# Edge placement in the segmented scatter: spare planes instead of a bounds check, segment base folded into the running counts, and the same-block mask moved from VectorE to PSUM accumulation plus ScalarE

A Trainium2 kernel in raw Bass, reviewed for correctness before it was run.

## The reference

~~~python
import numpy as np
import jax
import jax.numpy as jnp
def _softmax(x, axis=-1):
    return jax.nn.softmax(x, axis=axis)
def _gelu(x):
    return jax.nn.gelu(x, approximate=True)
def _silu(x):
    return jax.nn.silu(x)
def _sigmoid(x):
    return jax.nn.sigmoid(x)
def _layernorm(x, axis=-1, eps=1e-05):
    m = jnp.mean(x, axis=axis, keepdims=True)
    v = jnp.var(x, axis=axis, keepdims=True)
    return (x - m) / jnp.sqrt(v + eps)
def _scatter_add(tgt, idx, src, axis=0):
    return tgt.at[idx].add(src)
def _segment_sum(src, seg, n):
    return jax.ops.segment_sum(src, seg, n)
kernel_name = 'mk_gnn_preln_d1_gnn_r8_4d08a3'
def setup_inputs(seed: int=0):
    np.random.seed(seed)
    _w = jnp.asarray
    def _rec_inputs():
        import jax
        import jax.numpy as jnp
        _gk = jax.random.key(seed)
        x = -0.000202 + 1 * jax.random.normal(jax.random.fold_in(_gk, 1), (12500, 64), jnp.float32)
        src = jax.random.randint(jax.random.fold_in(_gk, 2), (400000,), 0, 12500, jnp.int32)
        dst = jax.random.randint(jax.random.fold_in(_gk, 3), (400000,), 0, 12500, jnp.int32)
        _o = jnp.argsort(dst, stable=True)
        src = src[_o]
        dst = dst[_o]
        edge_attr_32 = -5.16925e-05 + 1.00005 * jax.random.normal(jax.random.fold_in(_gk, 12), (400000, 32), jnp.float32)
        return (x, src, dst, edge_attr_32)
    x, src, dst, edge_attr_32 = _rec_inputs()
    def _L0_gnn_setup():
        import jax, jax.numpy as jnp
        import numpy as np
        N_NODES = 12500
        N_EDGES = 400000
        EDGE_OUT = 32
        HID = 128
        NODE_OUT = 64
        N_GRAPHS = 16
        key = jax.random.key(seed)
        ks = jax.random.split(key, 9)
        x = jax.random.normal(ks[0], (N_NODES, 64), dtype=jnp.float32)
        edge_index = jax.random.randint(ks[1], (2, N_EDGES), 0, N_NODES, dtype=jnp.int64)
        edge_attr = jax.random.normal(ks[2], (N_EDGES, EDGE_OUT), dtype=jnp.float32)
        u = jax.random.normal(ks[3], (N_GRAPHS, 1), dtype=jnp.float32)
        batch = jnp.sort(jax.random.randint(ks[4], (N_NODES,), 0, N_GRAPHS, dtype=jnp.int64))
        d_in = 3 * EDGE_OUT + 1
        W1 = jax.random.normal(ks[5], (d_in, HID), dtype=jnp.float32) / np.sqrt(d_in)
        b1 = jnp.zeros((HID,), dtype=jnp.float32)
        W2 = jax.random.normal(ks[6], (HID, NODE_OUT), dtype=jnp.float32) / np.sqrt(HID)
        b2 = jnp.zeros((NODE_OUT,), dtype=jnp.float32)
        return {'x': x, 'edge_index': edge_index, 'edge_attr': edge_attr, 'u': u, 'batch': batch, 'W1': W1, 'b1': b1, 'W2': W2, 'b2': b2}
    _L0_gnn_all = _L0_gnn_setup()
    _L0_gnn_in = {k: v for k, v in _L0_gnn_all.items() if k in ('u', 'W1', 'b1', 'W2', 'b2')}
    del _L0_gnn_all
    return {'x': x, 'src': src, 'dst': dst, 'edge_attr_32': edge_attr_32, 'L0_gnn_u': _L0_gnn_in['u'], 'L0_gnn_W1': _L0_gnn_in['W1'], 'L0_gnn_b1': _L0_gnn_in['b1'], 'L0_gnn_W2': _L0_gnn_in['W2'], 'L0_gnn_b2': _L0_gnn_in['b2']}
def reference(x, src, dst, edge_attr_32, L0_gnn_u, L0_gnn_W1, L0_gnn_b1, L0_gnn_W2, L0_gnn_b2):
    import jax
    import jax.numpy as jnp
    def _L0_gnn_ref(x, edge_index, edge_attr, u, batch, W1, b1, W2, b2):
        import jax, jax.numpy as jnp
        import numpy as np
        N_NODES = 12500
        N_EDGES = 400000
        EDGE_OUT = 32
        HID = 128
        NODE_OUT = 64
        N_GRAPHS = 16
        N = x.shape[0]
        row = edge_index[0]
        seg_sum = jax.ops.segment_sum(edge_attr, row, num_segments=N)
        seg_max = jax.ops.segment_max(edge_attr, row, num_segments=N)
        cnt = jax.ops.segment_sum(jnp.ones((edge_attr.shape[0], 1), edge_attr.dtype), row, num_segments=N)
        seg_mean = seg_sum / jnp.maximum(cnt, 1.0)
        seg_max = jnp.where(cnt > 0, seg_max, 0.0)
        h = jnp.concatenate([seg_sum, seg_max, seg_mean, u[batch]], axis=1)
        h = jax.nn.relu(h @ W1 + b1)
        return h @ W2 + b2
    edge_index = jnp.stack([src, dst])
    batch0 = jnp.zeros((12500,), jnp.int32)
    h = jnp.maximum(_layernorm(x, axis=-1), 0.0)
    x = x + _L0_gnn_ref(h, edge_index, edge_attr_32, L0_gnn_u, batch0, L0_gnn_W1, L0_gnn_b1, L0_gnn_W2, L0_gnn_b2)
    return x
_drawn_inputs = setup_inputs
def setup_inputs(seed=0):
    import zlib
    import numpy as np
    out = dict(_drawn_inputs(seed))
    spreads = {'L0_gnn_b1': (0.0, 0.289), 'L0_gnn_b2': (0.0, 0.1)}
    factors = {'L0_gnn_u': 3.002}
    for name, (base, spread) in spreads.items():
        noise = np.random.default_rng([zlib.crc32(name.encode()), seed]).standard_normal(out[name].shape)
        drawn = base * np.exp(spread * noise) if base else spread * noise
        out[name] = jnp.asarray(drawn.astype(out[name].dtype))
    for name, factor in factors.items():
        out[name] = (out[name] * factor).astype(out[name].dtype)
    return out
~~~

## The kernel before

This version passed the check below.

Parts that the change does not touch are left out, as marked.

~~~python
from contextlib import ExitStack
import numpy as np
import concourse.bass as bass
from concourse import mybir
FP32 = mybir.dt.float32
BF16 = mybir.dt.bfloat16
I32 = mybir.dt.int32
ALU = mybir.AluOpType
ACT = mybir.ActivationFunctionType
AXIS_X = mybir.AxisListType.X
FLT_MAX = float(np.finfo(np.float32).max)
SEGMENTS = [(4, 8, 1), (13, 14, 1), (57, 36, 3), (24, 18, 2), (17, 15, 1), (10, 12, 1)]
BLOCKS = 98
PLANE = 128 * BLOCKS
BASE = [sum(s[1] for s in SEGMENTS[:k]) for k in range(len(SEGMENTS) + 1)]
FILLS = 6
FILL_CHUNKS = 17
PLANES = BASE[1] + FILLS * FILL_CHUNKS
assert BASE[-1] <= PLANES
def build(nc, x, src, edge_attr, u, w1, b1, w2, b2, out, rows):
    P = 128
    EDGES, FEAT = edge_attr.shape
    NODES, NODE_OUT = x.shape
    HID = w1.shape[1]
    assert -(-NODES // P) == BLOCKS
    TILES = EDGES // P
    GROUP = 5
    GROUPS = 5
    CHUNK = GROUP * GROUPS
    CHUNKS = TILES // CHUNK
    assert EDGES == P * CHUNK * CHUNKS
    G_ALL = CHUNKS * GROUPS
    SLOTS = 7
    COLS = SLOTS * FEAT
    ROUNDS = BLOCKS // (2 * SLOTS)
    HALVES = 2 * ROUNDS
    assert ROUNDS * 2 * SLOTS == BLOCKS
    CAT = 3 * FEAT
    FULL_P = NODES // BLOCKS
    REST = NODES - FULL_P * BLOCKS
    BANK_COLS = 512
    LEAD = 3
    SP_LEAD = 1
    LAG_OUT = 4
    EARLY, MIDDLE, REMAIN = 3 * FILLS, 8 * FILLS, 6 * FILLS
    SEGS = len(SEGMENTS)
    LAST = SEGS - 1
# ... lines 48 to 56 left out
    DEPTH = max(depth)
    RANKS = max(ranks)
    def levels(n):
# ... lines 60 to 63 left out
        return out_levels
    pair_base = [ROUNDS * sum(parts[:s]) for s in range(SEGS)]
    PAIRS = ROUNDS * sum(parts)
    last_steps = 4 + len(levels(depth[LAST]))
    pair_steps = [6 + d for d in depth[:LAST]] + [2 * last_steps]
    step_base = [sum(ROUNDS * parts[j] * pair_steps[j] for j in range(s)) for s in range(SEGS + 1)]
    STEPS = step_base[SEGS]
    HALF_LAST = depth[LAST] // 2
    assert HALF_LAST * 2 == depth[LAST]
    src_view = src.rearrange("(p t) -> p t", p=P)
    edge_view = edge_attr.rearrange("(p t) f -> p (t f)", p=P)
    ctx = ExitStack()
    with ctx:
        def sb(name, shape, dt):
            return ctx.enter_context(nc.sbuf_tensor(name, shape, dt))
        def ps(name, shape, dt):
            return ctx.enter_context(nc.psum_tensor(name, shape, dt))
        def sem(name):
            return ctx.enter_context(nc.semaphore(name))
        iota_i = sb("iota_i", [P, P], I32)
        iota_b = sb("iota_b", [P, P], BF16)
        iota_f = sb("iota_f", [P, RANKS], FP32)
        before_f = sb("before_f", [P, P], FP32)
        before_b = sb("before_b", [P, P], BF16)
        ident_f = sb("ident_f", [P, P], FP32)
        ident_b = sb("ident_b", [P, P], BF16)
        FILL = PLANE * FEAT // P // 2
        zeros = sb("zeros", [P, FILL], FP32)
        win = sb("win", [P, 2, DEPTH, COLS], FP32)
        raised = sb("raised", [P, 2, DEPTH, COLS], FP32)
        src_i = win[:, 0, :, :].rearrange("p r n -> p (r n)")[:, 0:TILES].bitcast(I32)
        owner = raised[:, 0, :, :].rearrange("p r n -> p (r n)")[:, 0:TILES]
        src_f = sb("src_f", [P, TILES], FP32)
        owner_2 = sb("owner_2", [P, TILES, 2], BF16)
        block_2 = sb("block_2", [P, TILES, 2], BF16)
        run_sum = sb("run_sum", [P, BLOCKS, FEAT], FP32)
        run_max = sb("run_max", [P, BLOCKS, FEAT], FP32)
        x_sb = sb("x_sb", [P, BLOCKS * NODE_OUT], FP32)
        hot_block = sb("hot_block", [P, CHUNK, BLOCKS], BF16)
        hot_owner = sb("hot_owner", [P, CHUNK, P], BF16)
        lent = sb("lent", [P, 2, GROUPS, GROUP * P], BF16)
        hot_block_t = lent[0:BLOCKS, 0, :, :]
        earlier = lent[:, 1, :, :]
        start_sb = sb("start_sb", [BLOCKS, GROUP, P], BF16)
        picked = sb("picked", [P, GROUP, P], BF16)
        rank_f = sb("rank_f", [P, CHUNK], FP32)
        rank_c = sb("rank_c", [P, CHUNK], FP32)
        position = sb("position", [P, CHUNK], I32)
        edges = sb("edges", [P, GROUPS, GROUP * FEAT], FP32)
        shift = sb("shift", [BLOCKS, SEGS, P], FP32)
        shift_all = sb("shift_all", [P, 1], FP32)
        seg_count = sb("seg_count", [BLOCKS, P], FP32)
        left_t = sb("left_t", [P, BLOCKS], FP32)
        left_sum = sb("left_sum", [P, BLOCKS], FP32)
        most_s = sb("most_s", [P, 1], FP32)
# ... lines 119 to 135 left out
        LATE = 4
# ... lines 137 to 202 left out
        PLACE_BANK = [0, 1, 0, 1, 0]
        PLACE_USER = [1, 3, 2, 2, 2]
        LAG_TRANSPOSE, LAG_SAME, LAG_EARLIER, LAG_PLACE = 1, 2, 3, 4
        BANK_TILES = BANK_COLS // P
        SPANS = [(0, 4), (4, SLOTS)]
# ... lines 208 to 211 left out
        X_SPANS = [(0, FULL_P // 16 * 16), (FULL_P // 16 * 16, FULL_P)]
# ... lines 213 to 216 left out
        OUT_SEMS = [out_sems[k][HALVES - 1] for k in range(LATE)]
        def place_slot(j):
            return place_ps[:, PLACE_BANK[j] * BANK_COLS:PLACE_BANK[j] * BANK_COLS + P]
        def has(n, lag):
            return n is None or lag <= n < G_ALL + lag
        def placed_segment(n, s):
# ... lines 223 to 256 left out
        def _(sp):
            end = end_register(sp, "sp_end")
            sp.dma_start(src_i, src_view).then_inc(src_loaded, 16)
            def fill(plane, done):
                sp.dma_start(rows[bass.ds(plane * PLANE, PLANE), :].rearrange("(p k b) f -> p k (b f)", p=P, k=2),
                             zeros[:, :].unsqueeze(1).to_broadcast([P, 2, FILL])).then_inc(done, 16)
            def load_group(c, at, k):
                sp.dma_start(edges[:, k, :], edge_view[:, bass.ds((at * CHUNK + k * GROUP) * FEAT, GROUP * FEAT)])\
# ... lines 265 to 273 left out
            sp.dma_start(b1_sb[:, :], b1.rearrange("(h o) -> h o", o=1)).then_inc(weights_loaded, 16)
            sp.dma_start(u_sb[:, :], u[0:1, :].to_broadcast([HID, 1])).then_inc(weights_loaded, 16)
            sp.dma_start(w2_sb[:, :], w2[:, :]).then_inc(weights_loaded, 16)
            sp.dma_start(b2_sb[:, :], b2.rearrange("(o n) -> o n", o=1).to_broadcast([P, NODE_OUT]))\
                .then_inc(weights_loaded, 16)
            sp.wait_ge(const_made, 1)
            with sp.Fori(0, end) as q:
                def load_x():
# ... lines 282 to 334 left out
                    if f < HALVES:
                        load_last(f)
                    if f >= LAG_OUT + 2:
                        store(f - LAG_OUT - 2)
                for k in range(LATE):
                    sp.wait_ge(out_written[k], q * OUT_SEMS[k] + OUT_SEMS[k])
                sp.sem_inc(pass_seen, 1)
                end_pass(sp, q, end)
        @block.gpsimd
        def _(pool):
            end = end_register(pool, "pool_end")
            nc.gpsimd.memset(zeros[:, :], 0.0).then_inc(const_made, 1)
            nc.gpsimd.memset(before_f[:, :], 1.0).then_inc(const_made, 1)
            nc.gpsimd.memset(ident_f[:, :], 0.0).then_inc(const_made, 1)
            nc.gpsimd.iota(iota_i[:, :], pattern=[[1, P]], base=0, channel_multiplier=0).then_inc(const_made, 1)
            pool.wait_ge(const_made, 4)
            nc.gpsimd.affine_select(out=before_f[:, :], in_=before_f[:, :], compare_op=ALU.is_gt, fill=0.0,
                                    base=0, pattern=[[1, P]], channel_multiplier=-1).then_inc(const_made, 1)
            nc.gpsimd.affine_select(out=ident_f[:, :], in_=ident_f[:, :], compare_op=ALU.not_equal, fill=1.0,
                                    base=0, pattern=[[1, P]], channel_multiplier=-1).then_inc(const_made, 1)
            for s in range(SEGS):
                nc.gpsimd.memset(shift[:, s, :], 0.0).then_inc(const_made, 1)
            nc.gpsimd.memset(run_sum[:, :, :], 0.0)
            nc.gpsimd.memset(run_max[:, :, :], -FLT_MAX).then_inc(results_cleared, 1)
            with pool.Fori(0, end) as q:
                for s in range(SEGS):
                    if s == 0:
                        pool.wait_ge(first_filled, q * (ranks[0] * 16) + ranks[0] * 16)
                    if s == 1:
                        pool.wait_ge(early_filled, q * (EARLY * 16) + EARLY * 16)
                    if s == 2:
                        pool.wait_ge(middle_filled, q * (MIDDLE * 16) + MIDDLE * 16)
                    if s == 3:
                        pool.wait_ge(late_filled, q * (REMAIN * 16) + REMAIN * 16)
                    pool.sem_inc(group_begun, 1)
                    with pool.Fori(first[s], first[s + 1]) as at:
                        c = q * CHUNKS + at
                        for k in range(GROUPS):
                            pool.wait_ge(position_ready, c * GROUPS + (k + 1))
                            pool.wait_ge(edges_loaded[k], c * 16 + 16)
                            pool.sem_inc(group_begun, 1)
                            for j in range(GROUP):
                                t = k * GROUP + j
                                nc.gpsimd.indirect_dma_start(
                                    out=rows[:, :],
                                    out_offset=bass.IndirectOffsetOnAxis(ap=position[:, t:t + 1], axis=0),
                                    in_=edges[:, k, j * FEAT:(j + 1) * FEAT], in_offset=None,
                                    bounds_check=(BASE[s] + ranks[s]) * PLANE - 1, oob_is_err=False)\
                                    .then_inc(edges_sent[k], 16)
                end_pass(pool, q, end)
        @block.tensor
        def _(pe):
            end = end_register(pe, "pe_end")
            pe.wait_ge(const_cast, 4)
            pe.wait_ge(const_made, 6 + SEGS)
            pe.sem_inc(unit_summed, 2)
            with pe.Fori(0, end) as q:
                def transpose_tile(m, slot, j, begin):
                    if j == 0:
                        pe.wait_ge(hot_ready, m + 1)
                        if not begin:
                            pe.wait_ge(hot_copied, m)
                    last = nc.tensor.transpose(hot_t_ps[0:BLOCKS, j * P:(j + 1) * P],
                                               hot_block[:, slot * GROUP + j, :], ident_b[:, :])
                    if j == GROUP - 1:
                        last.then_inc(hot_transposed, 1)
                def match_tile(m, slot, j, begin):
                    if j == 0:
                        pe.wait_ge(hot_copied, m + 1)
                    if j in (0, BANK_TILES) and not begin:
                        pe.wait_ge(earlier_ready, m * 2 - (1 if j == 0 else 0))
                    hot = hot_block_t[:, slot, j * P:(j + 1) * P]
                    last = nc.tensor.matmul(same_ps[:, j * P:(j + 1) * P], hot, hot, start=True, stop=True)
                    if j in (BANK_TILES - 1, GROUP - 1):
                        last.then_inc(same_ready, 1)
                def turn_counts(s):
                    if s > 0:
                        pe.wait_ge(sum_folded, q * (PAIRS * 2) + (pair_base[s] * 2 + 2))
                    nc.tensor.transpose(count_ps, seg_count[:, :], ident_f[0:BLOCKS, 0:BLOCKS])\
                        .then_inc(count_turned, 1)
                def open_segment(s):
                    if s > 0:
                        pe.wait_ge(count_copied, q * SEGS + s)
                    nc.tensor.matmul(start_ps[0:BLOCKS, 0:P], ident_f[0:BLOCKS, 0:BLOCKS], shift[:, s, :],
                                     start=True, stop=False, skip_group_check=True).then_inc(start_moved, 1)
                    if s > 0:
                        turn_counts(s - 1)
                def place_tile(m, slot, j, begin):
                    t = slot * GROUP + j
                    if j == 0:
                        pe.wait_ge(earlier_ready, m * 2 + 2)
                    pe.wait_ge(start_copied, m * GROUP + (j + 1))
                    nc.tensor.matmul(start_ps[0:BLOCKS, 0:P], hot_block[:, t, :], hot_owner[:, t, :],
                                     start=False, stop=False, skip_group_check=True).then_inc(start_moved, 1)
                    if not begin or j >= PLACE_USER[j]:
                        pe.wait_ge(picked_sum, m * GROUP + (j + 1 - PLACE_USER[j]))
                    nc.tensor.matmul(place_slot(j), hot_block_t[:, slot, j * P:(j + 1) * P], start_sb[:, j, :],
                                     start=True, stop=False)
                    nc.tensor.matmul(place_slot(j), earlier[:, slot, j * P:(j + 1) * P], hot_owner[:, t, :],
                                     start=False, stop=True).then_inc(place_ready, 1)
                def step(c, at, n, g, s):
                    group = c * GROUPS + g
# ... lines 437 to 448 left out
                def sum_ranks(pair, h, a, z):
                    s, p, _, _, _ = pair
                    if a == 0:
                        pe.wait_ge(win_loaded[h], p * 16 + 16)
                        pe.wait_ge(left_step, q * (3 * SEGS) + (3 * s + 3))
                        pe.wait_ge(sum_folded, p * 2 + (h + 2))
                    for r in range(a, z):
                        last = nc.tensor.matmul(side_sums[h], ident_f[:, :], win[:, h, r, :], start=(r == 0),
                                                stop=(r == depth[s] - 1))
                    if z == depth[s]:
                        last.then_inc(unit_summed, 1)
                def chunk(c, at, n, s, pair):
                    for g in range(GROUPS):
# ... lines 462 to 469 left out
                turn_counts(LAST)
                pe.wait_ge(left_step, q * (3 * SEGS) + 3 * SEGS)
                nc.tensor.transpose(most_ps, most_p[:, :], ident_f[:, :]).then_inc(most_turned, 1)
                pe.wait_ge(mlp_prep, q * 4 + 4)
                pe.wait_ge(turn_step, q * 2 + 1)
                def sum_last(f):
# ... lines 476 to 478 left out
                    for r in range(HALF_LAST):
                        last = nc.tensor.matmul(last_sums[h], ident_f[:, :], paired[:, h, r, :], start=(r == 0),
                                                stop=(r == HALF_LAST - 1))
                    last.then_inc(unit_summed, 1)
                def transpose_cat(f):
                    pe.wait_ge(cat_ready, q * HALVES + (f + 1))
                    if f > 0:
                        pe.wait_ge(cat_copied, q * (2 * HALVES) + 2 * f)
                    for k, (a, z) in enumerate(SPANS):
                        for b in range(a, z):
                            last = nc.tensor.transpose(cat_banks[k][:, (b - a) * P:(b - a + 1) * P],
                                                       cat[:, f % 2, b, :], ident_f[:, :])
                        last.then_inc(cat_transposed, 1)
                def sum_hidden(f):
                    for k, (a, z) in enumerate(SPANS):
# ... lines 494 to 496 left out
                        nc.tensor.matmul(hid_banks[k][:, 0:(z - a) * P], w1_sb[:, :], cat_t[:, a * P:z * P],
                                         start=True, stop=True).then_inc(hidden_summed, 1)
                def sum_out(f):
                    if f > 0:
                        pe.wait_ge(out_added, q * HALVES + f)
                    for k, (a, z) in enumerate(SPANS):
                        pe.wait_ge(hidden_ready, q * (2 * HALVES) + (2 * f + k + 1))
                        for b in range(a, z):
                            last = nc.tensor.matmul(misc_ps[:, b * NODE_OUT:(b + 1) * NODE_OUT],
                                                    hidden[:, b * P:(b + 1) * P], w2_sb[:, :], start=True, stop=True)
                    last.then_inc(out_summed, 1)
                for f in range(HALVES + 3):
                    for lag, work in ((0, sum_last), (1, transpose_cat), (2, sum_hidden), (3, sum_out)):
# ... lines 510 to 513 left out
        def _(act):
            end = end_register(act, "act_end")
            act.wait_ge(split_done, 3)
            nc.scalar.activation(owner_2[:, :, :], owner.unsqueeze(2).to_broadcast([P, TILES, 2]), ACT.Copy)\
                .then_inc(owner_paired, 1)
            with act.Fori(0, end) as q:
                def copy_count(value):
                    act.wait_ge(start_moved, value)
                    nc.scalar.activation(seg_count[:, :], start_ps[0:BLOCKS, 0:P], ACT.Copy).then_inc(count_copied, 1)
                def copy_start(m, j, s, opening, begin):
                    if opening and s > 0:
                        copy_count(m * GROUP + (q * SEGS + s))
                    act.wait_ge(start_moved, m * GROUP + (q * SEGS + (s + j + 1)))
                    if not begin:
                        act.wait_ge(place_ready, m * GROUP + (j + 1 - GROUP))
                    nc.scalar.activation(start_sb[:, j, :], start_ps[0:BLOCKS, 0:P], ACT.Copy)\
                        .then_inc(start_copied, 1)
                def step(c, at, n, g, s):
                    group = c * GROUPS + g
                    slot = (g - LAG_TRANSPOSE) % GROUPS
                    for j in range(GROUP):
                        if has(n, LAG_PLACE):
                            copy_start(group - LAG_PLACE, j, placed_segment(n, s), j == 0 and opens(n), n == LAG_PLACE)
                        if j == 3 and has(n, LAG_TRANSPOSE):
                            act.wait_ge(hot_transposed, group - LAG_TRANSPOSE + 1)
                            nc.scalar.activation(hot_block_t[:, slot, 0:2 * P], hot_t_ps[0:BLOCKS, 0:2 * P], ACT.Copy)
                    if has(n, LAG_TRANSPOSE):
                        nc.scalar.activation(hot_block_t[:, slot, 2 * P:], hot_t_ps[0:BLOCKS, 2 * P:GROUP * P], ACT.Copy)\
                            .then_inc(hot_copied, 1)
                def chunk(c, at, n, s, pair):
                    for g in range(GROUPS):
                        step(c, at, None if n is None else n + g, g, s)
                run_chunks(act, q, LEAD, chunk)
                for g in range(LAG_PLACE):
                    step(q * CHUNKS + CHUNKS, CHUNKS, G_ALL + g, g, LAST)
                copy_count(q * (TILES + SEGS) + TILES + SEGS)
                act.wait_ge(mlp_prep, q * 4 + 4)
                def concatenate(f):
                    act.wait_ge(half_reduced, q * HALVES + (f + 1))
                    if f >= 2:
                        act.wait_ge(cat_transposed, q * (2 * HALVES) + (2 * f - 2))
                    h = f % 2
                    nc.scalar.activation(cat[:, h, :, 0:FEAT], run_sum[:, f * SLOTS:(f + 1) * SLOTS, :], ACT.Copy)
                    for b in range(SLOTS):
                        at = f * SLOTS + b
                        nc.scalar.activation(cat[:, h, b, FEAT:2 * FEAT], run_max[:, at, :], ACT.Copy,
                                             scale=nonempty[:, at:at + 1])
                        last = nc.scalar.activation(cat[:, h, b, 2 * FEAT:CAT], run_sum[:, at, :], ACT.Copy,
                                                    scale=per_count[:, at:at + 1])
                    last.then_inc(cat_ready, 1)
                def copy_cat(f):
                    for k, (a, z) in enumerate(SPANS):
                        act.wait_ge(cat_transposed, q * (2 * HALVES) + (2 * f + k + 1))
                        if f > 0:
                            act.wait_ge(hidden_summed, q * (2 * HALVES) + (2 * f + k - 1))
                        nc.scalar.activation(cat_t[:, a * P:z * P], cat_banks[k][:, 0:(z - a) * P], ACT.Copy)\
                            .then_inc(cat_copied, 1)
                def make_hidden(f):
                    if f > 0:
                        act.wait_ge(out_summed, q * HALVES + f)
                    for k, (a, z) in enumerate(SPANS):
                        act.wait_ge(hidden_summed, q * (2 * HALVES) + (2 * f + k + 1))
                        nc.scalar.activation(hidden[:, a * P:z * P], hid_banks[k][:, 0:(z - a) * P],
                                             ACT.Relu, bias=bias1[:, 0:1]).then_inc(hidden_ready, 1)
                for f in range(HALVES + 2):
                    for lag, work in ((0, concatenate), (1, copy_cat), (2, make_hidden)):
                        if 0 <= f - lag < HALVES:
                            work(f - lag)
                end_pass(act, q, end)
        @block.vector
        def _(dve):
            end = end_register(dve, "dve_end")
            nc.vector.memset(x_sb[P - 32:P, :], 0.0).then_inc(x_cleared, 1)
            dve.wait_ge(const_made, 6)
            nc.vector.tensor_copy(iota_b[:, :], iota_i[:, :]).then_inc(const_cast, 1)
            nc.vector.tensor_copy(iota_f[:, :], iota_i[:, 0:RANKS]).then_inc(const_cast, 1)
            nc.vector.tensor_copy(before_b[:, :], before_f[:, :]).then_inc(const_cast, 1)
            nc.vector.tensor_copy(ident_b[:, :], ident_f[:, :]).then_inc(const_cast, 1)
            nc.vector.memset(turn[:, :], 1.0)
            nc.vector.memset(shift_all[:, :], 0.0)
            dve.sem_inc(win_raised, 2)
            dve.sem_inc(sum_folded, 2)
            dve.wait_ge(src_loaded, 16)
            nc.vector.tensor_copy(src_f[:, :], src_i).then_inc(split_done, 1)
            dve.wait_ge(split_done, 1)
            nc.vector.tensor_scalar(src_i, src_f[:, :], -(BLOCKS - 1) / 2, 1.0 / BLOCKS, ALU.add, ALU.mult)\
                .then_inc(split_done, 1)
            dve.wait_ge(split_done, 2)
            nc.vector.tensor_copy(owner, src_i).then_inc(split_done, 1)
            dve.wait_ge(split_done, 3)
            nc.vector.scalar_tensor_tensor(block_2[:, :, :], owner.unsqueeze(2).to_broadcast([P, TILES, 2]),
                                           -float(BLOCKS),
                                           src_f[:, :].unsqueeze(2).to_broadcast([P, TILES, 2]),
                                           ALU.mult, ALU.add).then_inc(split_done, 1)
            dve.wait_ge(const_cast, 4)
            dve.wait_ge(split_done, 4)
            dve.wait_ge(owner_paired, 1)
            with dve.Fori(0, end) as q:
                def make_hot(hot, ids, values, at, a, z):
                    pairs = values // 2
                    return nc.vector.tensor_tensor(
                        hot[:, a:z, :].rearrange("p t (v w) -> p t v w", w=2),
                        ids[:, bass.ds(at * CHUNK + a, z - a), :].unsqueeze(2).to_broadcast([P, z - a, pairs, 2]),
                        iota_b[:, 0:values].rearrange("p (v w) -> p v w", w=2).unsqueeze(1)
                        .to_broadcast([P, z - a, pairs, 2]), ALU.is_equal)
                def mark_earlier(m, slot, part):
                    a, z = ((0, BANK_TILES), (BANK_TILES, GROUP))[part]
                    dve.wait_ge(same_ready, m * 2 + (part + 1))
                    nc.vector.tensor_tensor(earlier[:, slot, a * P:z * P].rearrange("p (j m) -> p j m", j=z - a),
                                            same_ps[:, a * P:z * P].rearrange("p (j m) -> p j m", j=z - a),
                                            before_b[:, :].unsqueeze(1).to_broadcast([P, z - a, P]), ALU.mult)\
                        .then_inc(earlier_ready, 1)
                def pick_rank(m, slot, j):
                    t = slot * GROUP + j
                    dve.wait_ge(place_ready, m * GROUP + (j + 1))
                    nc.vector.tensor_tensor_reduce(out=picked[:, j, :], in0=place_slot(j), in1=hot_owner[:, t, :],
                                                   scale=1.0, scalar=0.0, op0=ALU.mult, op1=ALU.add,
                                                   accum_out=rank_f[:, t:t + 1]).then_inc(picked_sum, 1)
                def make_positions(m, slot, c, at, s, begin):
                    mine = slice(slot * GROUP, (slot + 1) * GROUP)
                    dve.wait_ge(picked_sum, m * GROUP + GROUP)
                    nc.vector.scalar_tensor_tensor(rank_c[:, mine], rank_f[:, mine], -float(ranks[s]), rank_f[:, mine],
                                                   ALU.mult, ALU.max).then_inc(rank_clamped, 1)
                    dve.wait_ge(rank_clamped, m * 2 + 1)
                    nc.vector.tensor_scalar(rank_c[:, mine], rank_c[:, mine], float(ranks[s]), float(PLANE),
                                            ALU.min, ALU.mult).then_inc(rank_clamped, 1)
                    dve.wait_ge(rank_clamped, m * 2 + 2)
                    if not begin:
                        dve.wait_ge(edges_sent[slot], c * (16 * GROUP))
                    nc.vector.scalar_tensor_tensor(position[:, mine], rank_c[:, mine], float(BASE[s] * PLANE),
                                                   src_f[:, bass.ds(at * CHUNK + slot * GROUP, GROUP)],
                                                   ALU.add, ALU.add).then_inc(position_ready, 1)
                def take_counts(s):
                    done = q * (3 * SEGS) + 3 * s
                    dve.wait_ge(count_turned, q * SEGS + (s + 1))
                    nc.vector.tensor_copy(left_t[:, :], count_ps).then_inc(left_step, 1)
                    dve.wait_ge(left_step, done + 1)
                    nc.vector.tensor_tensor(left_sum[:, :], left_sum[:, :], left_t[:, :], ALU.add)
                    nc.vector.reduce_max(most_s[:, :], left_t[:, :], axis=AXIS_X).then_inc(left_step, 1)
                    dve.wait_ge(left_step, done + 2)
                    nc.vector.scalar_tensor_tensor(most_p[:, :], most_s[:, :], -float(ranks[s]), most_p[:, :],
                                                   ALU.add, ALU.max).then_inc(left_step, 1)
                def step(c, at, n, g, s):
                    group = c * GROUPS + g
                    mine = placed_segment(n, s)
                    for j in range(GROUP):
                        if has(n, LAG_PLACE):
                            pick_rank(group - LAG_PLACE, (g - LAG_PLACE) % GROUPS, j)
                        if j in (0, 1) and has(n, LAG_EARLIER):
                            mark_earlier(group - LAG_EARLIER, (g - LAG_EARLIER) % GROUPS, j)
                        if j in (2, 3) and has(n, 0):
                            a, z = g * GROUP, (g + 1) * GROUP
                            if j == 2:
                                make_hot(hot_block, block_2, BLOCKS, at, a, z)
                            else:
                                make_hot(hot_owner, owner_2, P, at, a, z).then_inc(hot_ready, 1)
                    if has(n, LAG_PLACE):
                        make_positions(group - LAG_PLACE, (g - LAG_PLACE) % GROUPS, c - 1 if g < LAG_PLACE else c,
                                       at - 1 if g < LAG_PLACE else at, mine,
                                       n is not None and n < LAG_PLACE + GROUPS)
                    if opens(n) and mine > 0:
                        take_counts(mine - 1)
                def raise_part(s, h, col, r, a, z, steps):
                    mask = beyond[:, 0:(z - a) * SLOTS].rearrange("p (r b) -> p r b", b=SLOTS)
                    nc.vector.tensor_tensor(mask,
                                            left_t[:, bass.ds(col, SLOTS)].unsqueeze(1).to_broadcast([P, z - a, SLOTS]),
                                            iota_f[:, r + a:r + z].unsqueeze(2).to_broadcast([P, z - a, SLOTS]),
                                            ALU.is_le).then_inc(unit_step, 1)
                    dve.wait_ge(unit_step, steps + 1)
                    return nc.vector.scalar_tensor_tensor(
                        raised[:, h, a:z, :].rearrange("p r (b f) -> p r b f", f=FEAT),
                        mask.unsqueeze(3).to_broadcast([P, z - a, SLOTS, FEAT]), -FLT_MAX,
                        win[:, h, a:z, :].rearrange("p r (b f) -> p r b f", f=FEAT), ALU.mult, ALU.add)
                def raise_half(s, h, col, r, steps):
                    half = depth[s] // 2
# ... lines 689 to 691 left out
                def take_ranks(s, steps, a, z):
                    for r in range(max(a, 1), z):
                        prior = raised[:, :, 0, :] if r == 1 else peak
                        if r > 1:
                            dve.wait_ge(unit_step, steps + (r + 5))
                        nc.vector.tensor_tensor(peak, raised[:, :, r, :], prior, ALU.max).then_inc(unit_step, 1)
                def keep_peak(s, col, steps):
                    dve.wait_ge(unit_step, steps + (depth[s] + 5))
                    mine = run_max[:, bass.ds(col, 2 * SLOTS), :]
                    nc.vector.tensor_tensor(mine, mine, peak_ps[:, 0:2 * COLS].rearrange("p (b f) -> p b f", f=FEAT),
                                            ALU.max).then_inc(unit_step, 1)
                def take_max(h, col, steps):
                    left, done = depth[LAST], 3
                    for folded, kept in levels(depth[LAST]):
                        nc.vector.tensor_tensor(raised[:, h, 0:folded, :], raised[:, h, 0:folded, :],
                                                raised[:, h, left - folded:left, :], ALU.max).then_inc(unit_step, 1)
                        done += 1
                        dve.wait_ge(unit_step, steps + done)
# ... lines 710 to 751 left out
                dve.wait_ge(mlp_prep, prep + 1)
                nc.vector.tensor_scalar(divisor[:, :], left_sum[:, :], 1.0, None, ALU.max).then_inc(mlp_prep, 1)
                nc.vector.tensor_scalar(nonempty[:, :], left_sum[:, :], 0.0, None, ALU.is_gt).then_inc(mlp_prep, 1)
                dve.wait_ge(mlp_prep, prep + 3)
                nc.vector.reciprocal(per_count[:, :], divisor[:, :]).then_inc(mlp_prep, 1)
# ... lines 757 to 759 left out
                nc.vector.scalar_tensor_tensor(passes_i[:, :], most[:, :], 0.0, turn[:, :], ALU.is_gt, ALU.add)\
                    .then_inc(passes_ready, 1)
                nc.vector.tensor_scalar(turn[:, :], turn[:, :], 1.0, None, ALU.add).then_inc(turn_step, 1)
                for s in range(SEGS):
                    nc.vector.tensor_scalar(shift[:, s, :], shift[:, s, :], -float(ranks[s]), None, ALU.add)
                nc.vector.tensor_scalar(shift_all[:, :], shift_all[:, :], float(sum(ranks)), None, ALU.add)
                dve.wait_ge(x_loaded, q * (16 * (len(X_SPANS) + 1)) + 16 * (len(X_SPANS) + 1))
                nc.vector.tensor_tensor(x_sb[:, :].rearrange("p (b n) -> p b n", n=NODE_OUT),
                                        x_sb[:, :].rearrange("p (b n) -> p b n", n=NODE_OUT),
# ... lines 769 to 775 left out
                def reduce_last(f):
# ... lines 777 to 782 left out
                    nc.vector.tensor_tensor(paired[:, h, :, :], win[:, h, 0:HALF_LAST, :],
                                            win[:, h, HALF_LAST:2 * HALF_LAST, :], ALU.add).then_inc(pairs_added, 1)
                    raise_half(LAST, h, f * SLOTS, 0, steps)
                    dve.wait_ge(win_raised, p * 2 + (h + 3))
# ... lines 787 to 808 left out
def kernel(x, src, dst, edge_attr_32, L0_gnn_u, L0_gnn_W1, L0_gnn_b1, L0_gnn_W2, L0_gnn_b2):
# ... lines 810 to 815 left out
    for name, value in given.items():
        a = np.ascontiguousarray(value)
        arrays[f"in_{name}"] = a
        aps[name] = nc.dram_tensor(f"in_{name}", a.shape, mybir.dt.from_np(a.dtype), kind="ExternalInput").ap()
    edges, feat = aps["edge_attr"].shape
    out = nc.dram_tensor("out", aps["x"].shape, FP32, kind="ExternalOutput").ap()
    rows = nc.dram_tensor("sorted_rows", (PLANES * PLANE, feat), FP32, kind="Internal").ap()
# ... lines 823 to 826 left out
~~~

## The change

The change makes edge placement cheaper. Each segment's base plane is seeded into `shift`, so the picked rank is already a plane number. A single min/max clamp then sends out-of-pass edges to a spare plane between segments, and the scatter needs no bounds check. The strictly-earlier mask is built by accumulating a 0/-1 triangle with the block-match matmul in PSUM. ScalarE applies a Relu to the sum, which takes the `mark_earlier` work off VectorE.

~~~diff
--- before.py
+++ after.py
@@ -11,9 +11,9 @@
 FLT_MAX = float(np.finfo(np.float32).max)
 SEGMENTS = [(4, 8, 1), (13, 14, 1), (57, 36, 3), (24, 18, 2), (17, 15, 1), (10, 12, 1)]
 BLOCKS = 98
 PLANE = 128 * BLOCKS
-BASE = [sum(s[1] for s in SEGMENTS[:k]) for k in range(len(SEGMENTS) + 1)]
+BASE = [1 + sum(s[1] + 1 for s in SEGMENTS[:k]) for k in range(len(SEGMENTS) + 1)]
 FILLS = 6
 FILL_CHUNKS = 17
 PLANES = BASE[1] + FILLS * FILL_CHUNKS
 assert BASE[-1] <= PLANES
@@ -82,10 +82,10 @@
             return ctx.enter_context(nc.semaphore(name))
         iota_i = sb("iota_i", [P, P], I32)
         iota_b = sb("iota_b", [P, P], BF16)
         iota_f = sb("iota_f", [P, RANKS], FP32)
-        before_f = sb("before_f", [P, P], FP32)
-        before_b = sb("before_b", [P, P], BF16)
+        later_f = sb("later_f", [P, P], FP32)
+        later_b = sb("later_b", [P, P], BF16)
         ident_f = sb("ident_f", [P, P], FP32)
         ident_b = sb("ident_b", [P, P], BF16)
         FILL = PLANE * FEAT // P // 2
         zeros = sb("zeros", [P, FILL], FP32)
@@ -343,18 +343,18 @@
         @block.gpsimd
         def _(pool):
             end = end_register(pool, "pool_end")
             nc.gpsimd.memset(zeros[:, :], 0.0).then_inc(const_made, 1)
-            nc.gpsimd.memset(before_f[:, :], 1.0).then_inc(const_made, 1)
+            nc.gpsimd.memset(later_f[:, :], 0.0).then_inc(const_made, 1)
             nc.gpsimd.memset(ident_f[:, :], 0.0).then_inc(const_made, 1)
             nc.gpsimd.iota(iota_i[:, :], pattern=[[1, P]], base=0, channel_multiplier=0).then_inc(const_made, 1)
             pool.wait_ge(const_made, 4)
-            nc.gpsimd.affine_select(out=before_f[:, :], in_=before_f[:, :], compare_op=ALU.is_gt, fill=0.0,
+            nc.gpsimd.affine_select(out=later_f[:, :], in_=later_f[:, :], compare_op=ALU.is_gt, fill=-1.0,
                                     base=0, pattern=[[1, P]], channel_multiplier=-1).then_inc(const_made, 1)
             nc.gpsimd.affine_select(out=ident_f[:, :], in_=ident_f[:, :], compare_op=ALU.not_equal, fill=1.0,
                                     base=0, pattern=[[1, P]], channel_multiplier=-1).then_inc(const_made, 1)
             for s in range(SEGS):
-                nc.gpsimd.memset(shift[:, s, :], 0.0).then_inc(const_made, 1)
+                nc.gpsimd.memset(shift[:, s, :], float(BASE[s])).then_inc(const_made, 1)
             nc.gpsimd.memset(run_sum[:, :, :], 0.0)
             nc.gpsimd.memset(run_max[:, :, :], -FLT_MAX).then_inc(results_cleared, 1)
             with pool.Fori(0, end) as q:
                 for s in range(SEGS):
@@ -377,10 +377,9 @@
                                 t = k * GROUP + j
                                 nc.gpsimd.indirect_dma_start(
                                     out=rows[:, :],
                                     out_offset=bass.IndirectOffsetOnAxis(ap=position[:, t:t + 1], axis=0),
-                                    in_=edges[:, k, j * FEAT:(j + 1) * FEAT], in_offset=None,
-                                    bounds_check=(BASE[s] + ranks[s]) * PLANE - 1, oob_is_err=False)\
+                                    in_=edges[:, k, j * FEAT:(j + 1) * FEAT], in_offset=None)\
                                     .then_inc(edges_sent[k], 16)
                 end_pass(pool, q, end)
         @block.tensor
         def _(pe):
@@ -403,9 +402,15 @@
                         pe.wait_ge(hot_copied, m + 1)
                     if j in (0, BANK_TILES) and not begin:
                         pe.wait_ge(earlier_ready, m * 2 - (1 if j == 0 else 0))
                     hot = hot_block_t[:, slot, j * P:(j + 1) * P]
-                    last = nc.tensor.matmul(same_ps[:, j * P:(j + 1) * P], hot, hot, start=True, stop=True)
+                    if j in (0, BANK_TILES):
+                        a, z = ((0, BANK_TILES), (BANK_TILES, GROUP))[j // BANK_TILES]
+                        nc.tensor.matmul(same_ps[:, a * P:z * P].rearrange("p (j m) -> p j m", m=P), ident_b[:, :],
+                                         later_b[:, :].unsqueeze(1).to_broadcast([P, z - a, P]), start=True, stop=False,
+                                         skip_group_check=True)
+                    last = nc.tensor.matmul(same_ps[:, j * P:(j + 1) * P], hot, hot, start=False,
+                                            stop=j in (BANK_TILES - 1, GROUP - 1), skip_group_check=True)
                     if j in (BANK_TILES - 1, GROUP - 1):
                         last.then_inc(same_ready, 1)
                 def turn_counts(s):
                     if s > 0:
@@ -527,14 +532,21 @@
                     if not begin:
                         act.wait_ge(place_ready, m * GROUP + (j + 1 - GROUP))
                     nc.scalar.activation(start_sb[:, j, :], start_ps[0:BLOCKS, 0:P], ACT.Copy)\
                         .then_inc(start_copied, 1)
+                def mark_earlier(m, slot, part):
+                    a, z = ((0, BANK_TILES), (BANK_TILES, GROUP))[part]
+                    act.wait_ge(same_ready, m * 2 + (part + 1))
+                    nc.scalar.activation(earlier[:, slot, a * P:z * P], same_ps[:, a * P:z * P], ACT.Relu)\
+                        .then_inc(earlier_ready, 1)
                 def step(c, at, n, g, s):
                     group = c * GROUPS + g
                     slot = (g - LAG_TRANSPOSE) % GROUPS
                     for j in range(GROUP):
                         if has(n, LAG_PLACE):
                             copy_start(group - LAG_PLACE, j, placed_segment(n, s), j == 0 and opens(n), n == LAG_PLACE)
+                        if j in (0, 1) and has(n, LAG_EARLIER):
+                            mark_earlier(group - LAG_EARLIER, (g - LAG_EARLIER) % GROUPS, j)
                         if j == 3 and has(n, LAG_TRANSPOSE):
                             act.wait_ge(hot_transposed, group - LAG_TRANSPOSE + 1)
                             nc.scalar.activation(hot_block_t[:, slot, 0:2 * P], hot_t_ps[0:BLOCKS, 0:2 * P], ACT.Copy)
                     if has(n, LAG_TRANSPOSE):
@@ -586,9 +598,9 @@
             nc.vector.memset(x_sb[P - 32:P, :], 0.0).then_inc(x_cleared, 1)
             dve.wait_ge(const_made, 6)
             nc.vector.tensor_copy(iota_b[:, :], iota_i[:, :]).then_inc(const_cast, 1)
             nc.vector.tensor_copy(iota_f[:, :], iota_i[:, 0:RANKS]).then_inc(const_cast, 1)
-            nc.vector.tensor_copy(before_b[:, :], before_f[:, :]).then_inc(const_cast, 1)
+            nc.vector.tensor_copy(later_b[:, :], later_f[:, :]).then_inc(const_cast, 1)
             nc.vector.tensor_copy(ident_b[:, :], ident_f[:, :]).then_inc(const_cast, 1)
             nc.vector.memset(turn[:, :], 1.0)
             nc.vector.memset(shift_all[:, :], 0.0)
             dve.sem_inc(win_raised, 2)
@@ -615,15 +627,8 @@
                         hot[:, a:z, :].rearrange("p t (v w) -> p t v w", w=2),
                         ids[:, bass.ds(at * CHUNK + a, z - a), :].unsqueeze(2).to_broadcast([P, z - a, pairs, 2]),
                         iota_b[:, 0:values].rearrange("p (v w) -> p v w", w=2).unsqueeze(1)
                         .to_broadcast([P, z - a, pairs, 2]), ALU.is_equal)
-                def mark_earlier(m, slot, part):
-                    a, z = ((0, BANK_TILES), (BANK_TILES, GROUP))[part]
-                    dve.wait_ge(same_ready, m * 2 + (part + 1))
-                    nc.vector.tensor_tensor(earlier[:, slot, a * P:z * P].rearrange("p (j m) -> p j m", j=z - a),
-                                            same_ps[:, a * P:z * P].rearrange("p (j m) -> p j m", j=z - a),
-                                            before_b[:, :].unsqueeze(1).to_broadcast([P, z - a, P]), ALU.mult)\
-                        .then_inc(earlier_ready, 1)
                 def pick_rank(m, slot, j):
                     t = slot * GROUP + j
                     dve.wait_ge(place_ready, m * GROUP + (j + 1))
                     nc.vector.tensor_tensor_reduce(out=picked[:, j, :], in0=place_slot(j), in1=hot_owner[:, t, :],
@@ -631,23 +636,20 @@
                                                    accum_out=rank_f[:, t:t + 1]).then_inc(picked_sum, 1)
                 def make_positions(m, slot, c, at, s, begin):
                     mine = slice(slot * GROUP, (slot + 1) * GROUP)
                     dve.wait_ge(picked_sum, m * GROUP + GROUP)
-                    nc.vector.scalar_tensor_tensor(rank_c[:, mine], rank_f[:, mine], -float(ranks[s]), rank_f[:, mine],
-                                                   ALU.mult, ALU.max).then_inc(rank_clamped, 1)
-                    dve.wait_ge(rank_clamped, m * 2 + 1)
-                    nc.vector.tensor_scalar(rank_c[:, mine], rank_c[:, mine], float(ranks[s]), float(PLANE),
-                                            ALU.min, ALU.mult).then_inc(rank_clamped, 1)
-                    dve.wait_ge(rank_clamped, m * 2 + 2)
+                    nc.vector.tensor_scalar(rank_c[:, mine], rank_f[:, mine], float(BASE[s] + ranks[s]),
+                                            float(BASE[s] - 1), ALU.min, ALU.max).then_inc(rank_clamped, 1)
+                    dve.wait_ge(rank_clamped, m + 1)
                     if not begin:
                         dve.wait_ge(edges_sent[slot], c * (16 * GROUP))
-                    nc.vector.scalar_tensor_tensor(position[:, mine], rank_c[:, mine], float(BASE[s] * PLANE),
+                    nc.vector.scalar_tensor_tensor(position[:, mine], rank_c[:, mine], float(PLANE),
                                                    src_f[:, bass.ds(at * CHUNK + slot * GROUP, GROUP)],
-                                                   ALU.add, ALU.add).then_inc(position_ready, 1)
+                                                   ALU.mult, ALU.add).then_inc(position_ready, 1)
                 def take_counts(s):
                     done = q * (3 * SEGS) + 3 * s
                     dve.wait_ge(count_turned, q * SEGS + (s + 1))
-                    nc.vector.tensor_copy(left_t[:, :], count_ps).then_inc(left_step, 1)
+                    nc.vector.tensor_scalar(left_t[:, :], count_ps, -float(BASE[s]), None, ALU.add).then_inc(left_step, 1)
                     dve.wait_ge(left_step, done + 1)
                     nc.vector.tensor_tensor(left_sum[:, :], left_sum[:, :], left_t[:, :], ALU.add)
                     nc.vector.reduce_max(most_s[:, :], left_t[:, :], axis=AXIS_X).then_inc(left_step, 1)
                     dve.wait_ge(left_step, done + 2)
@@ -658,10 +660,8 @@
                     mine = placed_segment(n, s)
                     for j in range(GROUP):
                         if has(n, LAG_PLACE):
                             pick_rank(group - LAG_PLACE, (g - LAG_PLACE) % GROUPS, j)
-                        if j in (0, 1) and has(n, LAG_EARLIER):
-                            mark_earlier(group - LAG_EARLIER, (g - LAG_EARLIER) % GROUPS, j)
                         if j in (2, 3) and has(n, 0):
                             a, z = g * GROUP, (g + 1) * GROUP
                             if j == 2:
                                 make_hot(hot_block, block_2, BLOCKS, at, a, z)
~~~

## The check

The check is the build for the chip, then a run in the instruction-level simulator with its race detector on. The run must end, and the outputs must be finite and agree with the reference within bounds. The ways it can end:

A. it passes
B. a data race: two accesses to the same memory (SBUF, PSUM or DRAM) that nothing orders, a PSUM bank conflict among them
C. a semaphore race: a wait that different increments can meet, or an increment or clear that is not ordered with a wait and can change what the wait sees
D. deadlock or hang: instructions wait on each other for ever, whether the build finds the cycle, the simulator stops, or the run times out
E. NaN or inf turns up in an output or on the way
F. wrong values: finite, but they differ from the reference by more than the check allows
G. a read of memory that was never written or still holds another tile's data, or an access out of bounds
H. the build refuses the kernel: no space, an operand or instruction that the hardware rules do not allow, or a check of the builder such as low-precision accumulation
I. the chip stops the program with an error

## The review, before the run

**Mask arithmetic.** `later_f` is memset to 0, and `affine_select` keeps 0 where j-p > 0 and fills -1 elsewhere. The identity matmul writes that triangle, and the `hot`·`hot` matmul adds 0 or 1. Relu of the sum is the match where j > p and 0 elsewhere, which equals the old product with `before_b`. All values are exact. `later_b` and `ident_b` are covered by `pe.wait_ge(const_cast, 4)`.

**PSUM flags on `same_ps`.** The `start=True` matmul clears written-bits over its whole bank, as the Trainium skill's PSUM page states. Tiles 0..3 are 4×128 fp32 and fill one bank, so no other group's start can fall between the seed and those accumulations. Tile 4's seed is followed directly by its own matmul. The seed covers exactly the columns accumulated later, at most 512. Leaving tiles unstopped under `skip_group_check=True` already works for `start_ps`.

**`same_ps` reuse, PE against ACT.** Bank 0 for group m waits `earlier_ready >= 2m-1`, and bank 1 waits `2m`. Both waits stand before the new seed matmul. ACT now makes the same two increments per group in the same order. No PE write overlaps an ACT read.

**`earlier` reuse.** ACT writes the slot of group G-3 in step G; its previous reader was group G-8. `copy_start(G-4, 0)` has already waited `place_ready >= 5(G-4)-4`, which is past group G-6. The first five groups have no previous reader in the pass. PE reads after `earlier_ready >= 2m+2`.

**Hot tiles on DVE.** VectorE no longer waits `same_ready`. `make_hot` is still ordered behind `pick_rank` of the slot's previous group through `place_ready`.

**Deadlock.** In step G, ACT's part 0 needs `same_ready` from PE step G-1. Part 1 comes after `copy_start(.,1)`, which needs the `start_moved` of tile 0 in PE step G. The old VectorE order needed place tile 0 before match tile 0, and place tile 1 before match tile 4. A PE order that worked then satisfies the weaker ACT needs, also at a segment opening. The prologue (n=3) and the ACT epilogue (n up to G_ALL+2) cover every group.

**Counts.** `rank_clamped` now gets one increment per group and waits `m + 1`; m is global across passes. `earlier_ready` keeps two per group.

**Planes.** BASE becomes 1, 10, 25, 62, 81, 97, 110 and PLANES becomes 112. The highest target is plane 109, inside `rows`.
- EARLY fills 10..27, covering segment 1 (10..23) and its spare plane 24.
- MIDDLE reaches 75, covering segment 2 (25..60) and spare plane 61.
- REMAIN reaches 111.

These ranges assume the later fills start at BASE[1], as the PLANES formula suggests.

**Numerics.** `start_sb` is bf16 and now holds base plus count, at most about 110 in one pass, exact below 256. Positions stay under 1.41 million, exact in fp32. `take_counts` subtracts BASE[s] again, so `left_t`, `left_sum` and the masks from it keep their old meaning.

**Duplicate rows in spare planes.** Several out-of-range edges of one node in one segment go to the same row from unordered scatters. Nothing reads that row, but a race detector could object. It needs node counts above `ranks`; a second pass would make it common. With Poisson means near 1.0, 3.3, 14.6, 6.1, 4.4 and 2.6 against limits 8, 14, 36, 18, 15 and 12, about half a node overflows in expectation. The limits look chosen so that this data finishes in one pass with none.

**Least trusted place.** The call that fills segment 0's planes is not shown. BASE[0] moved from 0 to 1, while the wait is still `ranks[0] * 16`. If the call fills planes 0..7 literally, plane 8 is never written and is read as NaN by segment 0's load. If it loops to BASE[1], the increments exceed the wait. A fill at BASE[0]+r is right. The rest of the change follows BASE consistently, which favours the last reading, though no visible line proves it.

Chances: A 67, B 8, C 2, D 4, E 9, F 5, G 3, H 2, I 0.

Forecast: A

## The result

The version passed the check. It also gave the right result on a Trainium2 chip.

## Why

The change holds because each moved duty keeps an ordering the passing version already had, and each new number stays in range. The slips below were not run.

**Mask in PSUM.** One matmul with `start=True, stop=False` writes the 0/-1 triangle over all tiles of a bank part. The match matmuls then use `start=False` on those same columns. The PSUM page of the Trainium skill says a start clears the written-bits of the whole bank in the quadrants written, and that a later matmul without start adds where a bit is set. One seed per bank part therefore leaves every tile ready to add.

Had the four seeds of bank 0 been separate start matmuls issued before the matches, each would have cleared the bits of the tiles before it. Those matches would then have overwritten their triangles. Leaving the old `start=True` on the matches would have lost the triangle too, and Relu would have kept the full symmetric match.

**Reuse of `same_ps`.** PE waits `earlier_ready` at `m * 2 - (1 if j == 0 else 0)` before it touches a bank part. That wait stands above the new seed matmul. ACT gives the same two increments per group that VectorE gave, so bank 0 waits for 2m-1 and the second part for 2m. A seed placed above the wait could have overwritten values that ACT was still reading.

**Reuse of `earlier`.** In step G, ACT writes the slot of group G-3, last read by PE for group G-8. Just before that, except in the first steps of a pass, `copy_start` for group G-4 has waited for `place_ready` of at least 5(G-5)+1. This covers every tile up to group G-6.

**Hot tiles.** VectorE no longer waits on `same_ready`. In step G-1 its `pick_rank` calls wait on `place_ready` for group G-5, the earlier user of the slot that `make_hot` rewrites in step G. PE's reads of that group come no later in program order.

**Semaphore count.** `rank_clamped` falls from two increments per group to one, and the wait became `m + 1`. Keeping the old `m * 2 + 1` would have passed for group 0 and then asked for 3 at group 1, when only 2 exist.

**Planes.** BASE is 1, 10, 25, 62, 81, 97, 110 and PLANES is 112. The clamp runs from `BASE[s] - 1` to `BASE[s] + ranks[s]`, so targets span planes 0 to 109, inside `rows`. With the old BASE and no bounds check, an overflowing edge of any segment but the last would have landed in the first plane of the next segment.

**Numbers.** `start_sb` is bf16 and holds base plus count. A plane number of at most about 110 is exact there, and positions below 1.41 million are exact in fp32. `take_counts` subtracts `float(BASE[s])`, so `left_t` and `left_sum` keep their old meaning. Without that subtraction, the means and the depth masks would be wrong.

**Not settled.** The statements that choose which planes are filled and loaded are left out above, as is PE's step order. The pass shows that they fit, not how. If no node exceeded its segment's limit, no edge was sent to a spare plane, there was no second pass, and duplicate writes to spare rows were not run.

## On a chip

A simulator pass leaves open whether silicon's written-bits, which the Trainium skill's PSUM page describes as one per 32-partition quadrant and column, add the matches onto the seed as modelled. Here the chip gave the right result, which closes this for the data used. That unordered duplicate writes to spare rows would be harmless on the chip rests on the code, which is not seen to read those planes.

## The review in hindsight

The forecast of A was right. Two steps decided it: "The `start=True` matmul clears written-bits over its whole bank", followed by the check that the seed covers exactly the columns accumulated later, and the recount of `rank_clamped` and `earlier_ready`. The reuse of `earlier` was worked out with real group numbers and holds.

One step was weaker than it reads. The review found that "about half a node overflows in expectation" and went on to "The limits look chosen so that this data finishes in one pass with none". An expectation of one half does not establish "none": under that estimate the chance of at least one node over its limit is about two in five. The suspicion of a race in the spare planes was left open by the review. What the printed code does support is that the clamp runs from `BASE[s] - 1` to `BASE[s] + ranks[s]`, one plane before and one plane past the segment's data, so clamped edges land outside every segment's data planes.

The place named as least trusted, the fill of segment 0's planes, proved consistent with the new BASE.

## What to carry to other kernels

When a product mask is replaced by a seed accumulated in PSUM, check that one start matmul covers all columns of the bank accumulated afterwards, since each further start clears the whole bank's bits in the quadrants it writes. When work moves to another engine, recount its increments per trip, and look for a second ordering behind every wait the old engine no longer makes. When a bounds check is replaced by spare rows, work out the lowest and highest target of every segment. Also subtract a folded-in base wherever the count is used as a count.
